# A change to a kernel

A Trainium2 kernel in raw Bass. Each change is traced through the code before it is run; then its result is given, and at the end why.

## The inputs

The reference program's inputs, by name, type and shape:

~~~text
x: float32 [8, 1024, 512]
condB_zX: float32 [8]
condB_zY: float32 [8]
condB_zR: float32 [8]
itok_B_0_2: int32 [8]
itok_B_0_7: int32 [8]
itok_B_0_6: int32 [8]
L1_cond_W1: float32 [512, 128]
L1_cond_b1: float32 [128]
L1_cond_v: float32 [128]
L2_cond_weight: float32 [8, 512, 512]
L2_cond_bias: float32 [8, 512]
L3_cond_down_w: float32 [8, 512, 128]
L3_cond_down_b: float32 [8, 128]
L3_cond_up_w: float32 [8, 128, 512]
L3_cond_up_b: float32 [8, 512]
L3_cond_ln_g: float32 [8, 512]
L3_cond_ln_b: float32 [8, 512]
~~~

## The kernel

This version passes the check below. Parts that the changes do not touch are left out, as marked.

~~~python
from contextlib import ExitStack
import numpy as np
import concourse.bass as bass
from concourse import mybir
F32 = mybir.dt.float32
F32R = mybir.dt.float32r
I32 = mybir.dt.int32
ALU = mybir.AluOpType
ACT = mybir.ActivationFunctionType
AX = mybir.AxisListType
P = 128
BIG = -1.0e30
EPS = 1e-5
TABLE = 7
Z_X, Z_Y, CENTRE, MINUS_R, IS_PREFIX, IS_POSTFIX, IS_CLOZE = range(7)
def wait_past(eng, sem, count):
    if isinstance(count, int) and count <= 0:
        return
    eng.wait_ge(sem, count)
class Chain:
    def __init__(self, sem, per_batch):
        self.sem, self.per_batch, self.n, self.base = sem, per_batch, 0, 0
    def start(self, batch):
        self.n, self.base = 0, batch * self.per_batch
    def mark(self, ins):
        ins.then_inc(self.sem, 1)
        self.n += 1
        return self.n
    def wait(self, eng, n=None):
        eng.wait_ge(self.sem, self.base + (self.n if n is None else n))
    def end(self):
        assert self.n == self.per_batch, (self.n, self.per_batch)
def build(nc, x, condB_zX, condB_zY, condB_zR, itok_B_0_2, itok_B_0_7, itok_B_0_6,
          L1_W1, L1_b1, L1_v, L2_w, L2_b, L3_dw, L3_db, L3_uw, L3_ub, L3_g, L3_b, out):
    B, S, D = x.shape
    A = L1_W1.shape[1]
    NJ = S // P
    KD = D // P
    NC = NJ // 2
    NSUB, NPROF = L2_w.shape[0], L3_dw.shape[0]
    assert A == P and NJ == 8 and KD == 4
    HALF = S // 2
    NB = NJ * NJ
    MASK = P + NB + NJ
    YB, XB, TB, OB = 3, 3, 2, 4
    with ExitStack() as ctx:
        def sb(name, shape, dt=F32):
            return ctx.enter_context(nc.sbuf_tensor(name, shape, dt))
        def ps(name, cols):
            return ctx.enter_context(nc.psum_tensor(name, [P, cols], F32))
        def sem(name):
            return ctx.enter_context(nc.semaphore(name))
# ... lines 53 to 55 left out
        bias_rows_on = sb("bias_rows_on", [P, P], F32R)
        ones = sb("ones", [P, P])
        v_rep = sb("v_rep", [P, P])
        v_col = sb("v_col", [P, 1])
        b1_col = sb("b1_col", [P, 1])
        w1 = sb("w1", [P, KD, A])
        minus_half = sb("minus_half", [P, 1])
        raw3 = sb("raw3", [P, 3, B])
        iota_i = sb("iota_i", [P, NJ], I32)
        tok_i = sb("tok_i", [P, B], I32)
        tok_f = sb("tok_f", [P, B])
        table = sb("table", [P, TABLE, B])
        xn = sb("xn", [P, 2, 2, D + 2])
# ... lines 69 to 79 left out
        x2f = sb("x2f", [P, 2, S])
        x1t, x2h, x2l = [], [], []
        for q in range(2):
            with nc.sbuf_tensor(f"x1t{q}", [P, KD, S], F32) as a:
# ... lines 84 to 92 left out
        wu = sb("wu", [P, D])
        wuh = sb("wuh", [P, D], F32R)
        wul = sb("wul", [P, D], F32R)
# ... lines 96 to 100 left out
        g_in = sb("g_in", [P, D])
        g_row = sb("g_row", [P, D])
        zf = x2f[:, 0, :]
        zh = sb("zh", [P, S], F32R)
        zl = sb("zl", [P, S], F32R)
        x3 = sb("x3", [P, XB, D])
        o_sb = sb("o_sb", [P, OB, D])
        stats = sb("stats", [P, TB, 6])
        mv = sb("mv", [P, TB, 2])
        ve = sb("ve", [P, TB])
        rstd = sb("rstd", [P, TB])
        carrier = sb("carrier", [P, 1])
        ys = [ps(f"y{i}", D) for i in range(YB)]
        NF = 5
        front_ps = ctx.enter_context(nc.psum_tensor("front_ps", [P, NF, 512], F32))
        pair_a = front_ps[:, 0:2, :].rearrange("p b n -> p (b n)")
        pair_b = front_ps[:, 2:4, :].rearrange("p b n -> p (b n)")
        cbank = front_ps[:, 4, :]
        SN, ZG = cbank[:, 0:NJ], cbank[:, NJ:2 * NJ]
        BZ = pair_a[:, 512:513]
        GROUPS = ((0, 3), (3, 6), (6, 8))
        GROUP_BANK = ((0, 1, 2), (3, 4, 2))
        NG = len(GROUPS)
        off = [0]
        def cols(n):
            off[0] += n
            return small[:, off[0] - n:off[0]]
        MI = cols(NJ)
        MDIAG, MCAR, M, NEGM = cols(NJ), cols(NJ), cols(NJ), cols(NJ)
        KM = cols(NB)
        ARG = cols(2 * NJ + NB)
        EX = cols(2 * NJ + NB)
        E_ROW, KAP, ALH = EX[:, 0:NJ], EX[:, NJ:NJ + NB], EX[:, NJ + NB:]
        ZD, CC, ZT, RZ, AL = cols(NJ), cols((KD + 1) * NJ), cols(NJ), cols(NJ), cols(NJ)
# ... lines 135 to 141 left out
        up_loaded = sem("up_loaded")
# ... lines 143 to 167 left out
        x2s = sem("x2s")
        x2h_ready = sem("x2h_ready")
        x2l_ready = sem("x2l_ready")
# ... lines 171 to 179 left out
        wuh_ready = sem("wuh_ready")
        wul_ready = sem("wul_ready")
# ... lines 182 to 184 left out
        g_ready = sem("g_ready")
        z_ps = sem("z_ps")
        zf_ready = sem("zf_ready")
        zl_ready = sem("zl_ready")
        y_ps = sem("y_ps")
        x3_ready = sem("x3_ready")
        u_ps = sem("u_ps")
        y_free = sem("y_free")
        ve_ready = sem("ve_ready")
        rstd_ready = sem("rstd_ready")
        fin_done = sem("fin_done")
        dve_front = sem("dve_front")
        dve_back = sem("dve_back")
        dve_setup = sem("dve_setup")
        pool_own = sem("pool_own")
        x_loaded = [sem("x_loaded0"), sem("x_loaded1")]
        stored = [sem(f"stored{i}") for i in range(OB)]
        CREDIT = NJ
        CONST_DMAS, CONST_MADE = 7, 4
        X_DMAS = [6] + [3] * (NC - 2) + [6]
        def x_count(n, c):
            return n * 16 * sum(X_DMAS[c % 2::2]) + 16 * sum(X_DMAS[c % 2:c + 1:2])
        def before(t, ring):
            return t - ring if t >= ring else max(u for u in range(NJ) if u % ring == t % ring) - NJ
        def half(h):
            return slice(h * HALF, (h + 1) * HALF)
        def blk(j):
            return slice(j * P, (j + 1) * P)
        DIFFUSE_AT = ((0, 1), (2,), (3,), (), (), (), (), ())
        def run(eng, program):
            program(None, 0, 0)
            with eng.Fori(0, B - 2, 2) as i:
                program(i, i + 1, 1)
                program(i + 1, i + 2, 0)
            program(B - 2, B - 1, 1)
            program(B - 1, None, 0)
        block = ctx.enter_context(nc.Block())
        @block.sync
        def _(sp):
            def col(a):
                return a.rearrange("(p o) -> p o", o=1)
            def spread(a):
                return a.rearrange("(o b) -> o b", o=1).to_broadcast([P, B])
            def load_constants():
                sp.dma_start(w1[:, :, :], L1_W1.rearrange("(k p) a -> p k a", p=P)).then_inc(const_in, 16)
                sp.dma_start(b1_col[:, :], col(L1_b1)).then_inc(const_in, 16)
                sp.dma_start(v_col[:, :], col(L1_v)).then_inc(const_in, 16)
                for q, z in enumerate((condB_zX, condB_zY, condB_zR)):
                    sp.dma_start(raw3[:, q, :], spread(z)).then_inc(const_in, 16)
                sp.dma_start(tok_i[:, :], spread(itok_B_0_2)).then_inc(const_in, 16)
# ... lines 235 to 237 left out
                def get(dst, lo, hi):
                    src = x[bass.ds(n, 1), lo:hi, :]
                    if hi - lo == size:
                        src = src.rearrange("b (j p) d -> p (b j) d", p=P)
                    else:
                        src = src.rearrange("b p d -> p (b d)")
                    sp.dma_start(dst, src).then_inc(x_loaded[sl], 16)
# ... lines 245 to 260 left out
            def token(tok, n, count):
                return sp.value_load(tok.rearrange("(o b) -> o b", o=1)[:, bass.ds(n, 1)],
                                     min_val=0, max_val=count - 1)
            def load_weights(n):
# ... lines 265 to 278 left out
                for q, (a, i) in enumerate(((L2_b, subject), (L3_b, profile), (L3_ub, profile))):
                    sp.dma_start(rows[:, q, :], a[bass.ds(i, 1), :].to_broadcast([P, D])
                                 ).then_inc(row_loaded, 16)
                wait_past(sp, wul_ready, n)
                wait_past(sp, g_ready, n)
                sp.dma_start(wu[:, :], L3_uw[bass.ds(profile, 1), :, :].rearrange("s p h -> p (s h)")
                             ).then_inc(up_loaded, 16)
                sp.dma_start(g_in[:, :], L3_g[bass.ds(profile, 1), :].to_broadcast([P, D])
                             ).then_inc(up_loaded, 16)
            def front(n):
                load_x(n, 0)
                load_x(n, 1)
                load_weights(n)
                load_x(n, 2)
                load_x(n, 3)
# ... lines 294 to 298 left out
        def _(pool):
            own = [0]
            def link(ins):
                own[0] += 1
                ins.then_inc(pool_own, 1)
                pool.wait_ge(pool_own, own[0])
            def constants():
                link(pool.memset(ident[:, :], 0.0))
                pool.affine_select(out=ident[:, :], in_=ident[:, :], compare_op=ALU.not_equal, fill=1.0,
                                   base=0, pattern=[[-1, P]], channel_multiplier=1).then_inc(const_made, 1)
                link(pool.memset(masks[:, :, :], 0.0))
                for kind, (op, sign) in enumerate(((ALU.is_ge, 1), (ALU.is_ge, -1), (ALU.not_equal, 1))):
                    own_block = masks[:, kind, 0:P]
                    link(pool.affine_select(out=own_block, in_=own_block, compare_op=op, fill=BIG,
                                            base=0, pattern=[[-sign, P]], channel_multiplier=sign))
                for kind, (op, sign) in enumerate(((ALU.is_gt, 1), (ALU.is_gt, -1), (ALU.not_equal, 1))):
                    pairs = masks[:, kind, P:P + NB].rearrange("p (a b) -> p a b", b=NJ)
                    link(pool.affine_select(out=pairs, in_=pairs, compare_op=op, fill=BIG, base=0,
                                            pattern=[[sign, NJ], [-sign, NJ]], channel_multiplier=0))
                count = [masks[:, kind, P + NB:MASK] for kind in range(3)]
                link(pool.iota(iota_i[:, :], pattern=[[P, NJ]], base=1, channel_multiplier=1))
                link(pool.tensor_copy(count[0], iota_i[:, :]))
                link(pool.tensor_scalar(count[1], count[0], -1.0, float(S + 1), ALU.mult, ALU.add))
                pool.memset(count[2], float(S - 1)).then_inc(const_made, 1)
                link(pool.memset(ones[:, :], 1.0))
                link(pool.memset(minus_half[:, :], -0.5))
                link(pool.memset(bias_rows_f[:, :], 0.0))
                link(pool.memset(bias_rows_f[0:1, :], 1.0))
                link(pool.memset(bias_rows_f[64:65, :], 1.0))
                pool.wait_ge(const_in, 16 * CONST_DMAS)
                pool.tensor_scalar(v_rep[:, :], ones[:, :], v_col[:, 0:1], 0.0, ALU.mult,
                                   ALU.add).then_inc(const_made, 2)
            def neighbours(n, c):
                sl = c % 2
                pool.wait_ge(x_loaded[sl], x_count(n, c))
                pool.tensor_tensor(xu[:, sl, :, :], xu[:, sl, :, :], xd[:, sl, :, :],
                                   ALU.add).then_inc(pool_b, 1)
                pool.wait_ge(halo, NC * n + c + 1)
                pool.wait_ge(pool_b, NC * n + c + 1)
                pool.tensor_tensor(xd[:, sl, :, :], xn[:, sl, :, 0:D], xn[:, sl, :, 2:D + 2],
                                   ALU.add).then_inc(pool_a, 1)
            def sum_rows(n):
                pool.wait_ge(row_loaded, 48 * n + 48)
                pool.tensor_tensor(rows[:, 0, :], rows[:, 0, :], rows[:, 1, :],
                                   ALU.add).then_inc(row_sum_ready, 1)
                pool.tensor_tensor(rows[:, 2, :], rows[:, 2, :], rows[:, 1, :],
                                   ALU.subtract).then_inc(row_sum_ready, 1)
            def bias_rest(n):
                wait_past(pool, rstd_ready, NJ * n)
                pool.wait_ge(row_sum_ready, 2 * n + 2)
                pool.wait_ge(bias_h, n + 1)
                rest = bias[64:P, :, :]
                pool.tensor_tensor(rest, rows[64:P, 0:3:2, :], rest.bitcast(F32),
                                   ALU.subtract).then_inc(bias_ready, 1)
                pool.wait_ge(bias_ready, n + 1)
            def root(b, t):
                r = t % TB
                pool.wait_ge(ve_ready, NJ * b + t + 1)
                pool.tensor_tensor(rstd[:, r:r + 1], ve[:, r:r + 1], minus_half[:, :],
                                   ALU.pow).then_inc(rstd_ready, 1)
            def program(b, n, q):
                for t in range(NJ):
                    if n is not None:
                        for c in DIFFUSE_AT[t]:
                            neighbours(n, c)
                    if n is not None and t == 3:
                        sum_rows(n)
                    if b is not None and t >= 1:
                        root(b, t - 1)
                if b is not None:
                    root(b, NJ - 1)
                if n is not None:
                    bias_rest(n)
            constants()
            run(pool, program)
        @block.tensor
        def _(pe):
            mm = pe.matmul
            def split_product(dst, parts, first, last):
                for q, (lhs, rhs) in enumerate(parts):
                    ins = mm(dst, lhs, rhs, start=first and q == 0, stop=last and q == len(parts) - 1,
                             skip_group_check=True)
                return ins
            def transpose_x1(n, c):
                pe.wait_ge(l0_done, NC * n + c + 1)
                wait_past(pe, *((wtl_ready, 2 * n), (wtl_ready, 2 * n), (x1t_ready, NC * n + 1),
                                (x1t_ready, NC * n + 2))[c])
                pair = (pair_a, pair_b)[c % 2]
                for k in range(KD):
                    for j in range(2):
                        ins = pe.transpose(pair[:, k * 2 * P + j * P:k * 2 * P + (j + 1) * P],
                                           x1[:, 2 * c + j, blk(k)], ident[:, :])
                ins.then_inc(xt_ps, 1)
            def score_hidden(n, q):
                pe.wait_ge(x1t_ready, NC * n + NC)
                for h in range(2):
                    for k in range(KD):
                        ins = mm(pair_a[:, half(h)], w1[:, k, :], x1t[q][:, k, half(h)],
                                 start=k == 0, stop=k == KD - 1)
                    ins.then_inc(h_ps, 1)
            def scores(n):
                for h in range(2):
                    pe.wait_ge(th_ready, 2 * n + h + 1)
                    mm(pair_b[:, half(h)], v_rep[:, :], th[:, half(h)], start=True, stop=True
                       ).then_inc(sc_ps, 1)
                wait_past(pe, x2s, KD * NG * n)
                for j in range(NJ):
                    ins = mm(SN[:, j:j + 1], th[:, blk(j)], v_col[:, :], start=True, stop=True)
                ins.then_inc(sn_ps, 1)
            def down_through_w(n):
                pe.wait_ge(wn_ready, n + 1)
                pe.wait_ge(th_ready, 2 * n + 2)
                for hb in range(KD):
                    for ob in range(KD):
                        ins = mm(pair_a[:, blk(hb)], wn[:, ob, blk(hb)], wd[:, ob, :],
                                 start=ob == 0, stop=ob == KD - 1)
                ins.then_inc(v_ps, 1)
                for ob in range(KD):
                    ins = mm(BZ, wd[:, ob, :], b_col[:, ob:ob + 1], start=ob == 0, stop=ob == KD - 1)
                ins.then_inc(bz_ps, 1)
            def block_sums(n):
                pe.wait_ge(ex_ready, n + 1)
                mm(ZG, ones[:, :], E_ROW, start=True, stop=True).then_inc(g_ps, 1)
            def transpose_w(n, q):
                pe.wait_ge(*((x2s, KD * NG * (n + 1)), (zf_ready, 4 * n + 4))[q])
                pair = (pair_b, pair_a)[q]
                for hb in (2 * q, 2 * q + 1):
                    for ob in range(KD):
                        o = (hb % 2) * D + ob * P
                        ins = pe.transpose(pair[:, o:o + P], wn[:, ob, blk(hb)], ident[:, :])
                ins.then_inc(wt_ps, 1)
            def transpose_p(n):
                pe.wait_ge(pn_ready, n + 1)
                pe.wait_ge(vl_ready, n + 1)
                pe.wait_ge(bz_ready, n + 1)
                for j in range(NJ):
                    ins = pe.transpose(pair_a[:, blk(j)], pn[:, blk(j)], ident[:, :])
                ins.then_inc(pt_ps, 1)
            def transpose_alpha(n):
                pe.wait_ge(al_ready, n + 1)
                pe.wait_ge(sb_read, n + 1)
                for j in range(NJ):
                    ins = pe.transpose(pair_b[:, blk(j)], AL[:, j:j + 1].to_broadcast([P, P]), ident[:, :])
                ins.then_inc(al_ps, 1)
            def pool_own_block(n, k):
                for g, (j0, j1) in enumerate(GROUPS):
                    last = [u for u in range(NG * k + g)
                            if GROUP_BANK[u // NG % 2][u % NG] == GROUP_BANK[k % 2][g]]
                    if last:
                        pe.wait_ge(x2s, KD * NG * n + last[-1] + 1)
                    else:
                        pe.wait_ge(*((pt_ready, n + 1) if k == 0 and g < 2 else (alb_ready, n + 1)))
                    for j in range(j0, j1):
                        o = (j - j0) * (P + 1)
# ... lines 453 to 455 left out
            def adapter_down(n, q):
                pe.wait_ge(x2s, KD * NG * n + 2 * NG + 2)
                pe.wait_ge(vl_ready, n + 1)
                for h in range(2):
                    for k in range(KD):
                        if h == 0:
                            pe.wait_ge(x2l_ready, KD * n + k + 1)
                        ins = split_product(pair_a[:, half(h)], (
                            (vh[:, k, :], x2h[q][:, k, half(h)]), (vl[:, k, :], x2h[q][:, k, half(h)]),
                            (vh[:, k, :], x2l[q][:, k, half(h)])), k == 0, k == KD - 1)
                    ins.then_inc(z_ps, 1)
# ... lines 467 to 479 left out
            def adapter_up(b, t):
                y = ys[t % YB]
                pe.wait_ge(x3_ready, NJ * b + t + 1)
                if t == 0:
                    pe.wait_ge(wul_ready, b + 1)
                if t % (NJ // 2) == 0:
                    pe.wait_ge(zl_ready, 2 * b + t // (NJ // 2) + 1)
                mm(y[:, :], bias_rows_on[:, :], bias[:, 1, :], start=False, stop=False, skip_group_check=True)
                ins = split_product(y[:, :], ((zh[:, blk(t)], wuh[:, :]), (zh[:, blk(t)], wul[:, :]),
                                              (zl[:, blk(t)], wuh[:, :])), False, True)
                ins.then_inc(u_ps, 1)
            def program(b, n, q):
                for t in range(NJ):
                    if b is not None:
                        linear(b, 1 - q, t)
                    if n is not None:
                        if t == 1:
                            transpose_x1(n, 0)
                            transpose_x1(n, 1)
                        if t == 2:
                            transpose_x1(n, 2)
                        if t == 3:
                            transpose_x1(n, 3)
                            score_hidden(n, q)
                        if t == 4:
                            scores(n)
                            down_through_w(n)
                        if t == 5:
                            block_sums(n)
                        if t == 6:
                            transpose_p(n)
                            transpose_alpha(n)
                            pool_own_block(n, 0)
                            pool_own_block(n, 1)
                        if t == 7:
                            pool_own_block(n, 2)
                            pool_own_block(n, 3)
                    if b is not None and t >= 1:
                        adapter_up(b, t - 1)
                if n is not None:
                    transpose_w(n, 0)
                if b is not None:
                    adapter_up(b, NJ - 1)
                if n is not None:
                    adapter_down(n, q)
                    transpose_w(n, 1)
# ... lines 526 to 529 left out
        def _(act):
            def copy(dst, src):
                return act.activation(dst, src, ACT.Identity)
            def centre(n, c):
                sl = c % 2
                act.wait_ge(x_loaded[sl], x_count(n, c))
                copy(xn[:, sl, :, 0:D + 2:D + 1], xn[:, sl, :, 2:D:D - 3]).then_inc(halo, 1)
                act.wait_ge(cur_ready, n + 1)
                wait_past(act, p_mm, KD * n)
                act.activation(x1[:, 2 * c:2 * c + 2, :], xn[:, sl, :, 1:D + 1], ACT.Identity,
                               bias=cur[:, CENTRE:CENTRE + 1], scale=cur[:, MINUS_R:MINUS_R + 1]
                               ).then_inc(c_done, 1)
            def keep_x1t(n, q, c):
                act.wait_ge(xt_ps, NC * n + c + 1)
                wait_past(act, y_ps, NJ * (n - 1))
                pair = (pair_a, pair_b)[c % 2]
                copy(x1t[q][:, :, c * 2 * P:(c + 1) * 2 * P],
                     pair[:, :].rearrange("p (k q) -> p k q", k=KD)).then_inc(x1t_ready, 1)
            def hidden(n):
                wait_past(act, p_mm, KD * n)
                for h in range(2):
                    act.wait_ge(h_ps, 2 * n + h + 1)
                    act.activation(th[:, half(h)], pair_a[:, half(h)], ACT.Tanh,
                                   bias=b1_col[:, 0:1]).then_inc(th_ready, 1)
            def exps(n):
                act.wait_ge(arg_ready, n + 1)
                wait_past(act, g_ps, n)
                act.activation(EX, ARG, ACT.Exp).then_inc(ex_ready, 1)
                act.wait_ge(negm_ready, n + 1)
                for j in range(NJ):
                    ins = act.activation(pn[:, blk(j)], pn[:, blk(j)], ACT.Exp, bias=NEGM[:, j:j + 1],
                                         accum_out=ZD[:, j:j + 1])
                ins.then_inc(p_exp, 1)
            def round_v(n):
                act.wait_ge(v_ps, n + 1)
                wait_past(act, z_ps, 2 * n)
                copy(vh[:, :, :], pair_a[:, 0:KD * P].rearrange("p (k q) -> p k q", k=KD)
                     ).then_inc(vh_ready, 1)
            def round_w(n, q):
                act.wait_ge(wt_ps, 2 * n + q + 1)
                wait_past(act, y_ps, NJ * n)
                copy(wth[:, 2 * q:2 * q + 2, :], (pair_b, pair_a)[q].rearrange(
                    "p (k q) -> p k q", k=2)).then_inc(wth_ready, 1)
            def round_up(n):
                act.wait_ge(up_loaded, 32 * n + 32)
                wait_past(act, u_ps, NJ * n)
                copy(wuh[:, :], wu[:, :]).then_inc(wuh_ready, 1)
                act.wait_ge(row_sum_ready, 2 * n + 2)
                copy(bias[:, :, :], rows[:, 0:3:2, :]).then_inc(bias_h, 1)
            def keep_p(n):
                act.wait_ge(pt_ps, n + 1)
                copy(pt[:, :, P], E_ROW)
                copy(pt[:, :, 0:P], pair_a.rearrange("p (j l) -> p j l", l=P)).then_inc(pt_ready, 1)
                act.wait_ge(al_ps, n + 1)
                wait_past(act, x2s, KD * NG * n)
                copy(alb[:, :], pair_b[:, :]).then_inc(alb_ready, 1)
            def round_x2(n, q, k):
                act.wait_ge(x2s, NG * (KD * n + k + 1))
                copy(x2h[q][:, k, :], x2f[:, k % 2, :]).then_inc(x2h_ready, 1)
            def adapter_relu(n):
                act.wait_ge(bz_ready, n + 1)
                for h in range(2):
                    act.wait_ge(z_ps, 2 * n + h + 1)
                    act.activation(zf[:, half(h)], pair_a[:, half(h)], ACT.Relu,
                                   bias=bz[:, 0:1]).then_inc(zf_ready, 1)
                    act.activation(zh[:, half(h)], pair_a[:, half(h)], ACT.Relu,
                                   bias=bz[:, 0:1]).then_inc(zf_ready, 1)
            def keep_x3(b, t):
                act.wait_ge(y_ps, NJ * b + t + 1)
                act.wait_ge(fin_done, NJ * b + before(t, XB) + 1 + CREDIT)
                copy(x3[:, t % XB, :], ys[t % YB][:, :]).then_inc(x3_ready, 1)
            def store(b, t):
                act.wait_ge(fin_done, NJ * b + t + 1 + CREDIT)
                act.dma_start(out[bass.ds(b, 1), blk(t), :].rearrange("b p d -> p (b d)"),
                              o_sb[:, t % OB, :]).then_inc(stored[t % OB], 16)
            def program(b, n, q):
                for t in range(NJ):
                    if n is not None:
                        for c in DIFFUSE_AT[t]:
                            centre(n, c)
                    if b is not None:
                        keep_x3(b, t)
                        if t >= 3:
                            store(b, t - 3)
                    if n is not None:
                        if t == 1:
                            keep_x1t(n, q, 0)
                            keep_x1t(n, q, 1)
                        if t == 2:
                            keep_x1t(n, q, 2)
                        if t == 3:
                            keep_x1t(n, q, 3)
                            hidden(n)
                        if t == 4:
                            round_v(n)
                            exps(n)
                        if t == 6:
                            keep_p(n)
                            round_x2(n, q, 0)
                            round_x2(n, q, 1)
                        if t == 7:
                            round_x2(n, q, 2)
                            round_x2(n, q, 3)
                if b is not None:
                    store(b, NJ - 3)
                if n is not None:
                    round_w(n, 0)
                    round_up(n)
                if b is not None:
                    store(b, NJ - 2)
                    store(b, NJ - 1)
                if n is not None:
                    adapter_relu(n)
                    round_w(n, 1)
            act.wait_ge(const_in, 16 * CONST_DMAS)
            run(act, program)
            for q in range(OB):
                act.wait_ge(stored[q], 16 * (B * NJ // OB) + 16)
        @block.vector
        def _(dve):
            front = Chain(dve_front, 24 + NC * 2)
            back = Chain(dve_back, 2 * NJ)
            def by_j(a):
                return a.rearrange("p (a b) -> p a b", b=NJ)
            def make_table():
                made = [0]
                def link(ins):
                    made[0] += 1
                    ins.then_inc(dve_setup, 1)
                    dve.wait_ge(dve_setup, made[0])
                dve.wait_ge(const_in, 16 * CONST_DMAS)
                zx, zy, zr = (raw3[:, q, :] for q in range(3))
                link(dve.tensor_copy(tok_f[:, :], tok_i[:, :]))
                link(dve.tensor_copy(table[:, Z_X:Z_Y + 1, :], raw3[:, 0:2, :]))
                link(dve.tensor_scalar(table[:, MINUS_R, :], zr, -1.0, None, ALU.mult))
                link(dve.tensor_scalar(table[:, IS_PREFIX, :], tok_f[:, :], 0.0, None, ALU.is_equal))
                link(dve.tensor_scalar(table[:, IS_POSTFIX, :], tok_f[:, :], 1.0, None, ALU.is_equal))
                centre, cloze = table[:, CENTRE, :], table[:, IS_CLOZE, :]
                link(dve.tensor_scalar(centre, zx, -2.0, 1.0, ALU.mult, ALU.add))
                link(dve.scalar_tensor_tensor(out=centre, in0=zy, scalar=-2.0, in1=centre,
                                              op0=ALU.mult, op1=ALU.add))
                link(dve.tensor_tensor(centre, centre, zr, ALU.add))
                link(dve.tensor_scalar(cloze, table[:, IS_PREFIX, :], -1.0, 1.0, ALU.mult, ALU.add))
                link(dve.tensor_tensor(cloze, cloze, table[:, IS_POSTFIX, :], ALU.subtract))
                dve.wait_ge(const_made, CONST_MADE)
                dve.tensor_copy(bias_rows_on[:, :], bias_rows_f[:, :]).then_inc(table_made, 1)
            def take_scalars(n):
# ... lines 677 to 683 left out
                for kind, col in ((1, IS_POSTFIX), (0, IS_PREFIX)):
                    front.wait(dve)
                    front.mark(dve.scalar_tensor_tensor(
                        out=mask[:, :], in0=masks[:, kind, :], scalar=cur[:, col:col + 1],
                        in1=mask[:, :], op0=ALU.mult, op1=ALU.add))
            def diffuse(n, c):
# ... lines 690 to 694 left out
                dve.wait_ge(pool_b, NC * n + c + 1)
                front.wait(dve)
                front.mark(dve.scalar_tensor_tensor(out=o, in0=xd[:, sl, :, :], scalar=cur[:, Z_X:Z_X + 1],
                                                    in1=o, op0=ALU.mult, op1=ALU.add))
                front.wait(dve)
                dve.scalar_tensor_tensor(out=o, in0=xu[:, sl, :, :], scalar=cur[:, Z_Y:Z_Y + 1],
                                         in1=o, op0=ALU.mult, op1=ALU.add).then_inc(l0_done, 1)
            def add_identity(n):
                dve.wait_ge(wt_loaded, 64 * n + 64)
                diagonal = wn[:, :, :].rearrange("p k h -> p (k h)")
                for k in range(KD):
                    d = diagonal[:, k * (D + P):k * (D + P) + P]
                    ins = dve.tensor_tensor(d, d, ident[:, :], ALU.add)
                ins.then_inc(wn_ready, 1)
            def maxima(n):
# ... lines 710 to 720 left out
                ins.then_inc(sb_read, 1)
                front.wait(dve)
                front.mark(dve.tensor_reduce(MDIAG, pn[:, :].rearrange("p (j l) -> p j l", l=P),
                                             AX.X, ALU.max))
                dve.wait_ge(sb_read, n + 1)
                mi_all = MI.rearrange("p (o i) -> p o i", o=1).to_broadcast([P, NJ, NJ])
                front.mark(dve.tensor_tensor(by_j(KM), by_j(mask[:, P:P + NB]), mi_all, ALU.add))
                front.wait(dve)
                front.mark(dve.tensor_reduce(MCAR, by_j(KM), AX.X, ALU.max))
                front.wait(dve)
                front.mark(dve.tensor_tensor(M, MDIAG, MCAR, ALU.max))
                front.wait(dve)
                wait_past(dve, p_exp, n)
                dve.tensor_scalar(NEGM, M, -1.0, None, ALU.mult).then_inc(negm_ready, 1)
                dve.wait_ge(sn_ps, n + 1)
                front.mark(dve.tensor_tensor(ARG[:, 0:NJ], SN, MI, ALU.subtract))
                mcar_all = MCAR.rearrange("p (j o) -> p j o", o=1).to_broadcast([P, NJ, NJ])
                front.mark(dve.tensor_tensor(by_j(ARG[:, NJ:NJ + NB]), by_j(KM), mcar_all, ALU.subtract))
                dve.tensor_tensor(ARG[:, NJ + NB:], MCAR, M, ALU.subtract).then_inc(arg_ready, 1)
            def rest_v(n):
                dve.wait_ge(vh_ready, n + 1)
                dve.tensor_tensor(vl[:, :, :], pair_a[:, 0:KD * P].rearrange("p (k q) -> p k q", k=KD),
                                  vh[:, :, :].bitcast(F32), ALU.subtract).then_inc(vl_ready, 1)
            def probabilities(n):
                dve.wait_ge(g_ps, n + 1)
                dve.wait_ge(ex_ready, n + 1)
                front.mark(dve.tensor_tensor(prod[:, 0, :, :], ZG.rearrange("p (o i) -> p o i", o=1
                                             ).to_broadcast([P, NJ, NJ]), by_j(KAP), ALU.mult))
                front.wait(dve)
                dve.tensor_reduce(CC[:, 0:NJ], prod[:, 0, :, :], AX.X, ALU.add).then_inc(cc_ready, 1)
                dve.wait_ge(cc_ready, n + 1)
                front.mark(dve.tensor_tensor(ZT, ALH, CC[:, 0:NJ], ALU.mult))
                dve.wait_ge(p_exp, n + 1)
                front.wait(dve)
                front.mark(dve.tensor_tensor(ZT2, ZT, ZD, ALU.add))
                front.wait(dve)
                front.mark(dve.tensor_tensor(ZT, ZT2, mask[:, P + NB:MASK], ALU.mult))
                front.wait(dve)
                front.mark(dve.reciprocal(RZ, ZT))
                front.wait(dve)
                wait_past(dve, al_ps, n)
                dve.tensor_tensor(AL, ALH, RZ, ALU.mult).then_inc(al_ready, 1)
                for j in range(NJ):
                    ins = dve.scalar_tensor_tensor(out=pn[:, blk(j)], in0=pn[:, blk(j)],
# ... lines 765 to 767 left out
            def adapter_bias(n):
                dve.wait_ge(bz_ps, n + 1)
                wait_past(dve, zf_ready, 4 * n)
                dve.tensor_tensor(bz[:, :], BZ, bd_col[:, :], ALU.add).then_inc(bz_ready, 1)
            def rest_w(n, q):
                dve.wait_ge(wth_ready, 2 * n + q + 1)
                dve.tensor_tensor(wtl[:, 2 * q:2 * q + 2, :], (pair_b, pair_a)[q].rearrange(
                    "p (k q) -> p k q", k=2), wth[:, 2 * q:2 * q + 2, :].bitcast(F32),
                    ALU.subtract).then_inc(wtl_ready, 1)
            def rest_up(n):
                dve.wait_ge(wuh_ready, n + 1)
                dve.tensor_tensor(wul[:, :], wu[:, :], wuh[:, :].bitcast(F32),
                                  ALU.subtract).then_inc(wul_ready, 1)
                dve.wait_ge(up_loaded, 32 * n + 32)
                dve.tensor_copy(g_row[:, :], g_in[:, :]).then_inc(g_ready, 1)
            def carry_terms(n, k):
                dve.wait_ge(p_mm, KD * n + k + 1)
                for g, (j0, j1) in enumerate(GROUPS):
                    sums = front_ps[:, GROUP_BANK[k % 2][g], 0:(j1 - j0) * (P + 1)].rearrange(
                        "p (o i c) -> p o i c", o=1, c=P + 1)[:, :, :, P]
                    ins = dve.tensor_tensor(prod[:, k % 2, :, j0:j1], sums.to_broadcast([P, NJ, j1 - j0]),
                                            by_j(KAP)[:, :, j0:j1], ALU.mult)
                front.mark(ins)
            def add_carry(n, k):
                front.wait(dve)
                carry = CC[:, (k + 1) * NJ:(k + 2) * NJ]
                front.mark(dve.tensor_reduce(carry, prod[:, k % 2, :, :], AX.X, ALU.add))
                wait_past(dve, x2h_ready, KD * n + k - 1)
                wait_past(dve, x2l_ready, KD * n + k - 1)
                if k == 0:
                    dve.wait_ge(alb_ready, n + 1)
                    wait_past(dve, zl_ready, 2 * n)
                front.wait(dve)
                for g, (j0, j1) in enumerate(GROUPS):
                    for j in range(j0, j1):
                        o = (j - j0) * (P + 1)
                        ins = dve.scalar_tensor_tensor(
                            out=x2f[:, k % 2, blk(j)], in0=alb[:, blk(j)], scalar=carry[:, j:j + 1],
                            in1=front_ps[:, GROUP_BANK[k % 2][g], o:o + P], op0=ALU.mult, op1=ALU.add)
                    ins.then_inc(x2s, 1)
            def rest_x2(n, q, k):
                dve.wait_ge(x2h_ready, KD * n + k + 1)
                dve.wait_ge(x2s, NG * (KD * n + k + 1))
                dve.tensor_tensor(x2l[q][:, k, :], x2f[:, k % 2, :], x2h[q][:, k, :].bitcast(F32),
                                  ALU.subtract).then_inc(x2l_ready, 1)
            def rest_z(n):
                for h in range(2):
                    dve.wait_ge(zf_ready, 4 * n + 2 * h + 2)
                    dve.tensor_tensor(zl[:, half(h)], zf[:, half(h)], zh[:, half(h)].bitcast(F32),
                                      ALU.subtract).then_inc(zl_ready, 1)
            def normalise(b, t):
                y, r = ys[t % YB], t % TB
                if t == 0:
                    back.start(b)
                dve.wait_ge(u_ps, NJ * b + t + 1)
                back.mark(dve.bn_stats(stats[:, r, :], y[:, :]))
                if t == 0:
                    back.wait(dve)
                    dve.memset(carrier[:, :], 0.0)
                else:
                    finish(b, t - 1)
                back.mark(dve.bn_aggr(mv[:, r, :], stats[:, r, :]))
                back.wait(dve)
                dve.tensor_scalar(ve[:, r:r + 1], mv[:, r, 1:2], EPS, None, ALU.add).then_inc(ve_ready, 1)
                dve.wait_ge(g_ready, b + 1)
                dve.wait_ge(stored[t % OB], 16 * (NJ // OB * b + t // OB) + 16)
                dve.scalar_tensor_tensor(out=o_sb[:, t % OB, :], in0=y[:, :], scalar=mv[:, r, 0:1], in1=g_row[:, :],
                                         op0=ALU.subtract, op1=ALU.mult).then_inc(y_free, 1)
            def finish(b, t):
                r = t % TB
                dve.wait_ge(rstd_ready, NJ * b + t + 1)
                dve.wait_ge(y_free, NJ * b + t + 1 + CREDIT)
                dve.wait_ge(x3_ready, NJ * b + t + 1)
                back.wait(dve)
                dve.scalar_tensor_tensor(out=o_sb[:, t % OB, :], in0=o_sb[:, t % OB, :], scalar=rstd[:, r:r + 1],
                                         in1=x3[:, t % XB, :], op0=ALU.mult, op1=ALU.add
                                         ).then_inc(fin_done, 1)
            def program(b, n, q):
                for t in range(NJ):
                    if n is not None:
                        if t == 0:
                            take_scalars(n)
                        for c in DIFFUSE_AT[t]:
                            diffuse(n, c)
                        if t == 3:
                            add_identity(n)
                        if t == 4:
                            maxima(n)
                            rest_v(n)
                            adapter_bias(n)
                        if t == 5:
                            probabilities(n)
                        if t == 6:
                            carry_terms(n, 0)
                            add_carry(n, 0)
                            carry_terms(n, 1)
                            rest_x2(n, q, 0)
                            add_carry(n, 1)
                        if t == 7:
                            carry_terms(n, 2)
                            rest_x2(n, q, 1)
                            add_carry(n, 2)
                            carry_terms(n, 3)
                            rest_x2(n, q, 2)
                            add_carry(n, 3)
                            rest_x2(n, q, 3)
                    if b is not None and t >= 1:
                        normalise(b, t - 1)
                if n is not None:
                    rest_w(n, 0)
                if b is not None:
                    normalise(b, NJ - 1)
                    finish(b, NJ - 1)
                if n is not None:
                    rest_up(n)
                    rest_z(n)
                    rest_w(n, 1)
                    front.end()
            dve.sem_inc(y_free, CREDIT)
            dve.sem_inc(fin_done, CREDIT)
            for slot in range(OB):
# ... lines 889 to 891 left out
_INS = ["x", "condB_zX", "condB_zY", "condB_zR", "itok_B_0_2", "itok_B_0_7", "itok_B_0_6",
        "L1_cond_W1", "L1_cond_b1", "L1_cond_v", "L2_cond_weight", "L2_cond_bias", "L3_cond_down_w",
        "L3_cond_down_b", "L3_cond_up_w", "L3_cond_up_b", "L3_cond_ln_g", "L3_cond_ln_b"]
def kernel(**inputs):
# ... lines 896 to 899 left out
    for name in _INS:
        a = np.ascontiguousarray(inputs[name])
        arrays[f"in_{name}"] = a
        args.append(nc.dram_tensor(f"in_{name}", a.shape, mybir.dt.from_np(a.dtype),
                                   kind="ExternalInput").ap())
    out = nc.dram_tensor("out_0", inputs["x"].shape, F32, kind="ExternalOutput").ap()
# ... lines 906 to 908 left out
~~~

## The check

Each version is built for the chip and then run in the instruction-level simulator with its race detector on. The run must end, and the outputs must be finite and agree with the reference within bounds. A version can fail by a data race, a semaphore race, a deadlock, NaN or inf, wrong values, a read of memory that it has not written, or a refusal by the build. The simulator fills memory that was never written with NaN and refuses most reads of bytes that still belong to an earlier tile. The race detector takes semaphore waits and drains, with what follows from them, as order. Queue order serves between TensorE's matmuls and transposes, except in the row-tile case below; on another engine it does not order a compute instruction's write after an earlier compute instruction's read, whatever the distance. It also counts as data races, when nothing orders them, two engines on one PSUM bank and 32-partition quadrant, reads included; two matmuls from different row tiles of one tiling mode into one bank and quadrant; and two Pool instructions in which different Q7 cores both read or both write the same 16 partitions, the cores being counted from each operand's start partition. A wait on an engine's compute instruction covers its earlier compute instructions. Most reads of SBUF or PSUM bytes last written under another tensor's name are refused, padding included.

## Change 1, to the kernel above

~~~diff
--- before.py
+++ after.py
@@ -59,7 +59,6 @@
         v_col = sb("v_col", [P, 1])
         b1_col = sb("b1_col", [P, 1])
         w1 = sb("w1", [P, KD, A])
-        minus_half = sb("minus_half", [P, 1])
         raw3 = sb("raw3", [P, 3, B])
         iota_i = sb("iota_i", [P, NJ], I32)
         tok_i = sb("tok_i", [P, B], I32)
@@ -108,6 +107,7 @@
         stats = sb("stats", [P, TB, 6])
         mv = sb("mv", [P, TB, 2])
         ve = sb("ve", [P, TB])
+        minus_half = sb("minus_half", [P, 1])
         rstd = sb("rstd", [P, TB])
         carrier = sb("carrier", [P, 1])
         ys = [ps(f"y{i}", D) for i in range(YB)]
@@ -190,6 +190,7 @@
         x3_ready = sem("x3_ready")
         u_ps = sem("u_ps")
         y_free = sem("y_free")
+        mv_ready = sem("mv_ready")
         ve_ready = sem("ve_ready")
         rstd_ready = sem("rstd_ready")
         fin_done = sem("fin_done")
@@ -353,9 +354,28 @@
                 pool.wait_ge(bias_ready, n + 1)
             def root(b, t):
                 r = t % TB
+                pool.wait_ge(mv_ready, NJ * b + t + 1)
+                pool.tensor_scalar(ve[:, r:r + 1], mv[:, r, 1:2], EPS, None, ALU.add
+                                   ).then_inc(ve_ready, 1)
                 pool.wait_ge(ve_ready, NJ * b + t + 1)
                 pool.tensor_tensor(rstd[:, r:r + 1], ve[:, r:r + 1], minus_half[:, :],
                                    ALU.pow).then_inc(rstd_ready, 1)
+            def finish(b, t):
+                pool.wait_ge(rstd_ready, NJ * b + t + 1)
+                pool.wait_ge(y_free, NJ * b + t + 1 + CREDIT)
+                pool.wait_ge(x3_ready, NJ * b + t + 1)
+                pool.scalar_tensor_tensor(out=o_sb[:, t % OB, :], in0=o_sb[:, t % OB, :],
+                                          scalar=rstd[:, t % TB:t % TB + 1], in1=x3[:, t % XB, :],
+                                          op0=ALU.mult, op1=ALU.add).then_inc(fin_done, 1)
+            def rest_up(n):
+                pool.wait_ge(wuh_ready, n + 1)
+                pool.tensor_tensor(wul[:, :], wu[:, :], wuh[:, :].bitcast(F32),
+                                   ALU.subtract).then_inc(wul_ready, 1)
+            def rest_x2(n, q, k):
+                pool.wait_ge(x2h_ready, KD * n + k + 1)
+                pool.wait_ge(x2s, NG * (KD * n + k + 1))
+                pool.tensor_tensor(x2l[q][:, k, :], x2f[:, k % 2, :], x2h[q][:, k, :].bitcast(F32),
+                                   ALU.subtract).then_inc(x2l_ready, 1)
             def program(b, n, q):
                 for t in range(NJ):
                     if n is not None:
@@ -363,12 +383,20 @@
                             neighbours(n, c)
                     if n is not None and t == 3:
                         sum_rows(n)
+                    if n is not None and t == 7:
+                        for k in range(3):
+                            rest_x2(n, q, k)
                     if b is not None and t >= 1:
                         root(b, t - 1)
+                        finish(b, t - 1)
+                if n is not None:
+                    rest_x2(n, q, 3)
                 if b is not None:
                     root(b, NJ - 1)
+                    finish(b, NJ - 1)
                 if n is not None:
                     bias_rest(n)
+                    rest_up(n)
             constants()
             run(pool, program)
         @block.tensor
@@ -574,6 +602,8 @@
                 act.wait_ge(up_loaded, 32 * n + 32)
                 wait_past(act, u_ps, NJ * n)
                 copy(wuh[:, :], wu[:, :]).then_inc(wuh_ready, 1)
+                act.wait_ge(fin_done, NJ * n + CREDIT)
+                copy(g_row[:, :], g_in[:, :]).then_inc(g_ready, 1)
                 act.wait_ge(row_sum_ready, 2 * n + 2)
                 copy(bias[:, :, :], rows[:, 0:3:2, :]).then_inc(bias_h, 1)
             def keep_p(n):
@@ -648,7 +678,7 @@
         @block.vector
         def _(dve):
             front = Chain(dve_front, 24 + NC * 2)
-            back = Chain(dve_back, 2 * NJ)
+            back = Chain(dve_back, NJ)
             def by_j(a):
                 return a.rearrange("p (a b) -> p a b", b=NJ)
             def make_table():
@@ -774,12 +804,6 @@
                 dve.tensor_tensor(wtl[:, 2 * q:2 * q + 2, :], (pair_b, pair_a)[q].rearrange(
                     "p (k q) -> p k q", k=2), wth[:, 2 * q:2 * q + 2, :].bitcast(F32),
                     ALU.subtract).then_inc(wtl_ready, 1)
-            def rest_up(n):
-                dve.wait_ge(wuh_ready, n + 1)
-                dve.tensor_tensor(wul[:, :], wu[:, :], wuh[:, :].bitcast(F32),
-                                  ALU.subtract).then_inc(wul_ready, 1)
-                dve.wait_ge(up_loaded, 32 * n + 32)
-                dve.tensor_copy(g_row[:, :], g_in[:, :]).then_inc(g_ready, 1)
             def carry_terms(n, k):
                 dve.wait_ge(p_mm, KD * n + k + 1)
                 for g, (j0, j1) in enumerate(GROUPS):
@@ -805,11 +829,6 @@
                             out=x2f[:, k % 2, blk(j)], in0=alb[:, blk(j)], scalar=carry[:, j:j + 1],
                             in1=front_ps[:, GROUP_BANK[k % 2][g], o:o + P], op0=ALU.mult, op1=ALU.add)
                     ins.then_inc(x2s, 1)
-            def rest_x2(n, q, k):
-                dve.wait_ge(x2h_ready, KD * n + k + 1)
-                dve.wait_ge(x2s, NG * (KD * n + k + 1))
-                dve.tensor_tensor(x2l[q][:, k, :], x2f[:, k % 2, :], x2h[q][:, k, :].bitcast(F32),
-                                  ALU.subtract).then_inc(x2l_ready, 1)
             def rest_z(n):
                 for h in range(2):
                     dve.wait_ge(zf_ready, 4 * n + 2 * h + 2)
@@ -821,27 +840,15 @@
                     back.start(b)
                 dve.wait_ge(u_ps, NJ * b + t + 1)
                 back.mark(dve.bn_stats(stats[:, r, :], y[:, :]))
-                if t == 0:
-                    back.wait(dve)
-                    dve.memset(carrier[:, :], 0.0)
-                else:
-                    finish(b, t - 1)
-                back.mark(dve.bn_aggr(mv[:, r, :], stats[:, r, :]))
                 back.wait(dve)
-                dve.tensor_scalar(ve[:, r:r + 1], mv[:, r, 1:2], EPS, None, ALU.add).then_inc(ve_ready, 1)
+                dve.memset(carrier[:, :], 0.0)
+                dve.bn_aggr(mv[:, r, :], stats[:, r, :]).then_inc(mv_ready, 1)
+                dve.wait_ge(mv_ready, NJ * b + t + 1)
                 dve.wait_ge(g_ready, b + 1)
                 dve.wait_ge(stored[t % OB], 16 * (NJ // OB * b + t // OB) + 16)
-                dve.scalar_tensor_tensor(out=o_sb[:, t % OB, :], in0=y[:, :], scalar=mv[:, r, 0:1], in1=g_row[:, :],
-                                         op0=ALU.subtract, op1=ALU.mult).then_inc(y_free, 1)
-            def finish(b, t):
-                r = t % TB
-                dve.wait_ge(rstd_ready, NJ * b + t + 1)
-                dve.wait_ge(y_free, NJ * b + t + 1 + CREDIT)
-                dve.wait_ge(x3_ready, NJ * b + t + 1)
-                back.wait(dve)
-                dve.scalar_tensor_tensor(out=o_sb[:, t % OB, :], in0=o_sb[:, t % OB, :], scalar=rstd[:, r:r + 1],
-                                         in1=x3[:, t % XB, :], op0=ALU.mult, op1=ALU.add
-                                         ).then_inc(fin_done, 1)
+                dve.scalar_tensor_tensor(out=o_sb[:, t % OB, :], in0=y[:, :], scalar=mv[:, r, 0:1],
+                                         in1=g_row[:, :], op0=ALU.subtract, op1=ALU.mult
+                                         ).then_inc(y_free, 1)
             def program(b, n, q):
                 for t in range(NJ):
                     if n is not None:
@@ -861,25 +868,19 @@
                             carry_terms(n, 0)
                             add_carry(n, 0)
                             carry_terms(n, 1)
-                            rest_x2(n, q, 0)
                             add_carry(n, 1)
                         if t == 7:
                             carry_terms(n, 2)
-                            rest_x2(n, q, 1)
                             add_carry(n, 2)
                             carry_terms(n, 3)
-                            rest_x2(n, q, 2)
                             add_carry(n, 3)
-                            rest_x2(n, q, 3)
                     if b is not None and t >= 1:
                         normalise(b, t - 1)
                 if n is not None:
                     rest_w(n, 0)
                 if b is not None:
                     normalise(b, NJ - 1)
-                    finish(b, NJ - 1)
                 if n is not None:
-                    rest_up(n)
                     rest_z(n)
                     rest_w(n, 1)
                     front.end()
~~~

### Trace

1. The diff, in order.
 - `minus_half` is allocated later in SBUF, with the same shape and name.
 - A semaphore `mv_ready` is added.
 - Pool `root` gains the EPS add, which reads `mv` and writes `ve`.
 - Pool gains `finish` (`o_sb`, `rstd`, `x3`, `fin_done`), `rest_up` (`wul`, `wul_ready`) and `rest_x2` (`x2l`, `x2l_ready`), with new call sites.
 - ACT `round_up` gains a wait on `fin_done` and the copy `g_in` to `g_row` (`g_ready`).
 - DVE `back` shrinks to NJ per batch. `rest_up`, `rest_x2` and `finish` leave DVE, and `bn_aggr` now increments `mv_ready`.

2. Allocation. `minus_half` is still written by Pool in `constants()` under its own name before any `root`. No size changes, so nothing arises here.

3. Chain counts. `back` is marked only by `bn_stats`, once per tile, so 8 per batch against `Chain(dve_back, NJ)`. For tile 0, `back.wait` asks for 8b+1; for tile 7, 8b+8. `front` loses no mark, since `rest_x2` and `rest_up` marked none. The counts agree.

4. Does `fin_done` now suffer from two incrementing engines? DVE adds CREDIT=8 at the start; Pool adds 1 per tile. Pool's first `finish(0,0)` waits `y_free` >= 9, which needs DVE's `normalise(0,0)`, queued after `dve.sem_inc(fin_done, CREDIT)`. A wait on that instruction covers the earlier increment. The increments are ordered. `x2l_ready`, `wul_ready`, `ve_ready` and `g_ready` each have one incrementing engine in the printed lines.

5. Deadlock through `x2l_ready`? DVE `add_carry(n,2)` at t=7 waits 4n+1, so Pool's `rest_x2(n,q,0)`. Before it Pool runs `finish(b,5)`, which needs `normalise(b,5)`, at the end of DVE's t=6, already passed. `add_carry(n,1)` waits only 4n, the previous batch. `add_carry(n,3)` waits 4n+2, which is `rest_x2` k=1, needing x2h k=1 from ACT t=6. Pool k=2 needs ACT `round_x2(n,q,2)`, behind `keep_x3(b,7)`, whose `before(7,3)`=4 asks only for `finish(b,4)`. No cycle shows.

6. Deadlock through `round_up`? ACT waits `fin_done` 8n+8, which for b=n-1 is `finish(b,7)`. That needs `normalise(b,7)`, behind DVE `rest_w(n,0)`, which needs `wth_ready` 2n+1 from ACT's `round_w(n,0)`, earlier than `round_up`. Its `stored[3]` wait of 16(2b+2) needs `store(b,3)`, issued at ACT t=6. For n=0 the wait is 8, the credit. It advances.

7. `g_row`. DVE reads it in `normalise(b,7)`; `fin_done` 8n+8 follows `y_free` of that tile, so ACT's overwrite is ordered. `g_in` is present by `up_loaded` 32n+32. `wul`: Pool's write follows `wuh_ready` n+1, which follows `u_ps` 8n, so PE has finished reading.

8. `rstd` and `ve` rings, TB=2. Can `root(b,t+2)` overwrite `rstd[r]` while Pool's `finish(b,t)` still reads it? Between them Pool waits on `ve_ready` for t+1, an instruction after `finish(b,t)`, and the wait covers it. The read of `ve` by pow is covered by the `rstd_ready` wait. Both rings hold.

9. `mv` ring, TB=2: the reader of column 1 has moved engine. Pool reads `mv[:, r, 1:2]` in `root(b,t)`; DVE rewrites the same slot in `dve.bn_aggr(mv[:, r, :], ...)` for t+2. What makes DVE wait for Pool's read? In `normalise(b,t+2)` before `bn_aggr` stand `u_ps` and `back.wait`. `u_ps` for t+2 leads to `x3_ready` t+2, then to ACT's `fin_done` wait with `before(t+2,3)`=t-1, so `finish(b,t-1)`. Pool's read of tile t is issued after `finish(b,t-1)`, so it is not covered. DVE's own `mv_ready` waits say only that DVE wrote. The `stored` waits of t and t+1 concern tiles t-4 and t-3.

10. By hand, steady batch. Tile 0 read against `bn_aggr` of tile 2 (DVE t=3): DVE's `diffuse(n,3)` at t=2 waits `pool_b`, from Pool's t=2 after `root(b,0)`, so this pair is covered. Tile 1 read (Pool t=2, after `neighbours(n,3)`) against `bn_aggr` of tile 3 (DVE t=4, slot 1): `keep_x3(b,3)` has `before(3,3)`=0 and asks for `finish(b,0)` only. DVE's t=3 work, `add_identity`, waits on weights. `maxima` is partly left out, and nothing printed there touches Pool's `ve_ready` or later.

11. The last call, `program(B-1, None, 0)`, has no front work at all. Tile 0 in slot 0: Pool reads after `mv_ready` 8b+1. DVE `bn_aggr` of tile 2 needs `u_ps` 8b+3, and `keep_x3(b,2)` has `before(2,3)`=5-8=-3, the previous batch's tile 5. `linear` is left out; its usual dependence on a freed y bank could be met by DVE's `y_free`, which does not imply Pool's read. In the old code the EPS add and `bn_aggr` were both on DVE, followed by `finish`, which waited `rstd_ready`. That wait has gone from DVE with the block. The write after read is therefore unordered, a data race.

12. `bias_rest` and the Q7 cores. Its operands start at partition 64, so counted from the operand start core 0 serves 64-79, where full-height operations use core 4. Its `wait_past(pool, rstd_ready, NJ * n)` covers Pool's earlier work. For n>=1, `rest_x2` k=3 precedes `root(b,7)`, so it is covered, and `finish(b,7)` is covered because `bias_h` n+1 follows ACT's `fin_done` 8n+8.

13. For n=0 that wait is skipped. Pool runs `rest_x2` k=0..3 and then `bias_rest(0)`. `row_sum_ready` 2 is earlier. `bias_h` 1 follows ACT's `wt_ps` 1, which follows `x2s` 12; DVE's `add_carry(0,3)` waited `x2l_ready` 2, so only k=0 and k=1 are covered. k=2 and k=3 stay unordered with `bias_rest`, with different cores on partitions 64-79. The Trainium skill's GPSIMD page states that consecutive Pool instructions are no barrier between cores. This is a second data race, met in the prologue.

14. Operand legality. Pool's new operations touch only SBUF, so the ban on PSUM is kept. The Trainium skill does not say whether Pool takes `scalar_tensor_tensor`; nothing printed refuses it. The memset of `carrier` each tile follows `back.wait`, which covers the earlier memset.

15. Weighing. No cycle, wrong count or unwritten read was found. Two unordered pairs stand: the prologue's `rest_x2` against `bias_rest(0)`, met first, and Pool's read of `mv` against `bn_aggr` two tiles later. Both are absent orders rather than timing accidents. The forecast is a report of a data race.

Verdict before the run: it fails with a data race (chance of passing: 5 in 100).

### Result

The version was refused by the build.

~~~text
ValueError: I-440: Engine Pool is invalid for TensorScalarPtr instruction. Must be DVE. A scalar_tensor_tensor runs only on the Vector engine (DVE), and the compiler refuses the program. Use nc.vector.scalar_tensor_tensor
  line 401, in _: run(pool, program)
  line 218, in run: program(i, i + 1, 1)
  line 391, in program: finish(b, t - 1)
  line 367, in finish: pool.scalar_tensor_tensor(out=o_sb[:, t % OB, :], in0=o_sb[:, t % OB, :],
~~~

## Trying a fix

The message says that Pool cannot run `scalar_tensor_tensor`, which is a DVE instruction. The path is `run`, `program(i, i + 1, 1)`, `finish(b, t - 1)`; the change moved that call from DVE unaltered, and step 14 let it pass. It is the only such call printed on Pool. A repair that keeps `finish` on Pool can form `o_sb * rstd + x3` from a `tensor_scalar`, used as for `v_rep`, and a `tensor_tensor`, with a semaphore between them because the second reads the first's output. The refusal came before any simulation, so the two unordered pairs of steps 9 to 13 remain: `bn_aggr` needs `ve_ready` of tile t-2, and `bias_rest` needs all four `x2l_ready` increments of its batch.

~~~diff
--- before.py
+++ after.py
@@ -192,4 +192,5 @@
         y_free = sem("y_free")
         mv_ready = sem("mv_ready")
+        scaled = sem("scaled")
         ve_ready = sem("ve_ready")
         rstd_ready = sem("rstd_ready")
@@ -349,4 +350,5 @@
                 pool.wait_ge(row_sum_ready, 2 * n + 2)
                 pool.wait_ge(bias_h, n + 1)
+                pool.wait_ge(x2l_ready, KD * n + KD)
                 rest = bias[64:P, :, :]
                 pool.tensor_tensor(rest, rows[64:P, 0:3:2, :], rest.bitcast(F32),
@@ -365,7 +367,9 @@
                 pool.wait_ge(y_free, NJ * b + t + 1 + CREDIT)
                 pool.wait_ge(x3_ready, NJ * b + t + 1)
-                pool.scalar_tensor_tensor(out=o_sb[:, t % OB, :], in0=o_sb[:, t % OB, :],
-                                          scalar=rstd[:, t % TB:t % TB + 1], in1=x3[:, t % XB, :],
-                                          op0=ALU.mult, op1=ALU.add).then_inc(fin_done, 1)
+                pool.tensor_scalar(o_sb[:, t % OB, :], o_sb[:, t % OB, :], rstd[:, t % TB:t % TB + 1], 0.0,
+                                   ALU.mult, ALU.add).then_inc(scaled, 1)
+                pool.wait_ge(scaled, NJ * b + t + 1)
+                pool.tensor_tensor(o_sb[:, t % OB, :], o_sb[:, t % OB, :], x3[:, t % XB, :],
+                                   ALU.add).then_inc(fin_done, 1)
             def rest_up(n):
                 pool.wait_ge(wuh_ready, n + 1)
@@ -843,4 +847,6 @@
                 back.wait(dve)
                 dve.memset(carrier[:, :], 0.0)
+                if t >= 2:
+                    dve.wait_ge(ve_ready, NJ * b + t - 1)
                 dve.bn_aggr(mv[:, r, :], stats[:, r, :]).then_inc(mv_ready, 1)
                 dve.wait_ge(mv_ready, NJ * b + t + 1)
~~~

Both Pool forms already occur in the kernel, and `scaled` counts one per tile. For t of 2 and more, `ve_ready` covers tile t-2; tiles 0 and 1 are covered because `u_ps` follows `wul_ready` b+1, and so the earlier batch's roots. Pool issues root t-2 before anything that needs normalise t, and `rest_x2` before `bias_rest`, so neither wait closes a cycle. The risk is another unordered pair, perhaps through a left-out line; a pass is likely. Chance of passing: 82 in 100.

The patched version passed the check.

The run confirms that the split `finish` is accepted and that the whole passes, in the simulator; it was not run on a chip. The patch cures the fault and keeps `finish` on Pool, but gives up its single fused instruction. The added waits on `ve_ready` and `x2l_ready` were not tested alone, so no run shows either race; for n>=1 the second repeats order that step 12 already found.

## Why change 1 failed

The deciding rule comes from the build's message: `scalar_tensor_tensor`, here the fused multiply and add of `finish`, runs on DVE alone. Before the change the line stood in DVE's `finish`, on the permitted engine. A per-partition scalar is not by itself refused on Pool, since the passing kernel builds `v_rep` that way. The refusal falls while the program is written, so no wait or count bears on it.

On a chip. The build refuses this version, so no program exists and nothing reaches a chip.

The trace in hindsight. Step 14 failed. It rested on "nothing printed refuses it", so the lack of a printed refusal was taken as permission. The printed code gave a warning: in the kernel before the change each printed `scalar_tensor_tensor` is issued by `dve`, while Pool uses `tensor_tensor`, `tensor_scalar`, `affine_select` and the like. That is a pattern, not proof, but it left the question open, and a build refusal precedes any race.

The two races of steps 9 to 13 were never simulated on their own. The waits quoted in them recount correctly, though step 11 rests partly on `linear`, which is left out. Step 10 missed an order for tile 1 by looking no further than `maxima`: before `normalise(b, 3)` DVE also runs `rest_v(n)`, whose `vh_ready` wait needs ACT's `round_v(n)`, queued after `keep_x3(b, 4)` has waited for `finish(b, 1)`. In a steady batch that pair is therefore ordered; the last call of step 11 has no `rest_v`, so this order is absent there. The patched version orders both pairs: `bn_aggr` waits `ve_ready` at `NJ * b + t - 1` from t=2 on, and `bias_rest` waits `x2l_ready` at `KD * n + KD`, which is 4 for n=0 and covers k=2 and k=3. Its pass shows that the build takes the new `finish` and that the check finds no race; it does not show which of those waits was needed.

Step 15 ranked possible run-time faults, and the verdict named a data race, without having established that a program would exist.

To carry over. When a change moves an instruction to another engine, check first that the builder accepts that exact operation there; for `scalar_tensor_tensor` only DVE is accepted, even though Pool takes `tensor_scalar` with a pointer scalar and `tensor_tensor`.
